# Graph network layer: edge scatter-sum, normalization, three-layer MLP, residual

A Trainium2 kernel in raw Bass, and a series of changes to it. Each change is traced through the code, then its result is given.

Edges come in groups of 512, and 14 groups form a node tile; the tensor engine multiplies edge rows in `raw` by one-hot windows made on the vector engine, collects the sums in `stage`, and adds the copies in `staged` into the banks of `agg_ps` at offsets loaded from `offset_row`. The vector and GpSimd engines compute normalization statistics, the scalar engine normalizes and applies the activations, and the tensor engine runs three matmul layers, the first two with high and low parts. A branch, `general_path`, handles groups whose destinations do not fit their window. Every engine has a prologue and then the same `pipeline` of steps, in which tiles alternate between two buffer slots by parity. All cross-engine order comes from explicit semaphores; in the steps most awaited counts are functions of the tile index.

## The inputs

The reference program's inputs, by name, type and shape:

~~~text
x: float32 [12500, 128]
src: int32 [200000]
dst: int32 [200000]
edge_attr_48: float32 [200000, 48]
L0_gnn_W1: float32 [176, 256]
L0_gnn_b1: float32 [256]
L0_gnn_W2: float32 [256, 256]
L0_gnn_b2: float32 [256]
L0_gnn_W3: float32 [256, 128]
L0_gnn_b3: float32 [128]
~~~

## The kernel

This version passes the check below. Parts that the changes do not touch are left out, as marked.

~~~python
from contextlib import ExitStack
import concourse.bass as bass
from concourse import mybir
ALU = mybir.AluOpType
ACT = mybir.ActivationFunctionType
AX = mybir.AxisListType
F32 = mybir.dt.float32
F32R = mybir.dt.float32r
I32 = mybir.dt.int32
def gnn_kernel(nc, x, dst, edge_attr, W1, b1, W2, b2, W3, b3, out):
    N, D = x.shape
    E, ED = edge_attr.shape
    HID = W1.shape[1]
    P = 128
    M = HID // P
    EPS = 1e-5
    PER = 4
    GROUP = P * PER
    NG = -(-E // GROUP)
    TAIL_P = (E - (NG - 1) * GROUP) // PER
    NPG = GROUP * N // E
    GPT = 14
    HALF = GPT // 2
    TILE = NPG * GPT
    TP = TILE // PER
    NT = -(-N // TILE)
    LAST_P = (N - (NT - 1) * TILE) // PER
    BANK = 512
    OVER = BANK - TILE
    WINDOW = 42
    REACH = (WINDOW - 1) / 2
    EARLY = 3
    SLACK = EARLY * NPG
    ROWS = 4
    FULL_ROWS = NG // P
    LAST_G = NG - FULL_ROWS * P
    FAR = float(1 << 20)
    ROW2 = 64
    MAGIC = 1.5 * 2.0 ** 23
    assert N * GROUP == NPG * E and E % PER == 0 and N % PER == 0
    PAIRS = GPT // 2
    STAGED = PAIRS * WINDOW
    assert WINDOW <= OVER and FULL_ROWS == ROWS - 1
    LOOP_FIRST, LOOP_END = 4, 22
    WARM0, WARM1 = 10, 6
    STEPS = NT + 2
    def groups_of(i, half):
        g0 = i * GPT + half * HALF if isinstance(i, int) else 0
        n = min(HALF, NG - g0)
        return n, min(n, NG - 1 - g0)
    def nodes_p(t):
        return LAST_P if isinstance(t, int) and t == NT - 1 else TP
    with ExitStack() as ctx:
        def sb(name, shape, dt=F32):
            return ctx.enter_context(nc.sbuf_tensor(name, shape, dt))
        def ps(name, shape, dt=F32):
            return ctx.enter_context(nc.psum_tensor(name, shape, dt))
        def sem(name):
            return ctx.enter_context(nc.semaphore(name))
# ... lines 60 to 72 left out
        one = sb("one", [P, 1])
        window_i = sb("window_i", [P, WINDOW], I32)
        window = sb("window", [P, WINDOW])
        minus_half = sb("minus_half", [P, PER])
        dst_rows = sb("dst_rows", [P, ROWS, GROUP], I32)
        rel_rows = sb("rel_rows", [P, ROWS, GROUP])
        farthest = sb("farthest", [P, ROWS])
        centre_i = sb("centre_i", [P, ROWS], I32)
        first_i = sb("first_i", [P, ROWS], I32)
        g = {n: sb("g_" + n, [P, ROWS]) for n in (
            "base", "middle", "minus_middle", "centre", "tilet", "tile", "tile_half", "pair", "parity",
            "begin", "in_tile", "at_centre", "other", "if_before", "if_behind", "from_centre",
            "drift", "place", "before", "behind", "moved1", "moved2", "moved3", "ok1", "ok2", "ok3",
            "valid", "invalid", "far", "chosen", "placed", "shift")}
        rel = sb("rel", [P, NG, PER])
        offset_row = sb("offset_row", [1, ROWS * P], I32)
        any_invalid = sb("any_invalid", [1, 1], I32)
        raw = sb("raw", [P, 4, HALF, PER, ED])
        onehot = sb("onehot", [P, 4, HALF * PER, WINDOW])
        staged = sb("staged", [ROW2 + ED, 2, PAIRS, WINDOW])
        agg_carry = sb("agg_carry", [ED, NT * TILE + OVER])
        POOL_ZEROS = 2 * TILE
        ACT_ZEROS = (POOL_ZEROS, 14 * TILE, 25 * TILE, NT * TILE + OVER)
        gen_onehot = onehot[:, 2:4].rearrange("p s e w -> p (s e w)")[:, 0:PER * TILE].rearrange(
            "p (j n) -> p j n", j=PER)
        x_t = sb("x_t", [P, 2, PER, D])
        stats = sb("stats", [P, PER, 6])
        meanvar = sb("meanvar", [P, 2, PER, 2])
# ... lines 101 to 118 left out
        w1e_in = load_w[0:ROW2 + ED, (M + 1) * HID:(M + 2) * HID]
        gen_rel = h[:, :, :].rearrange("p m n -> p (m n)")[:, 0:NG * PER].rearrange(
            "p (g j) -> p g j", j=PER)
        tile_cols = xn[:, 1].rearrange("p q d -> p (q d)")[:, 0:TILE]
        tile_i = resid[:, 1].rearrange("p q d -> p (q d)")[:, 0:TILE].bitcast(I32)
        gen_raw = resid[:, 0].rearrange("p q d -> p (q d)")[:, 0:PER * ED].rearrange("p (j d) -> p j d", j=PER)
        gen_cols = sb("gen_cols", [P, PER])
# ... lines 126 to 133 left out
        def rows_turned(c, banks=row_banks):
            return banks[c][:, 0:PER * (P if c < FULL_ROWS else LAST_G)].rearrange("p (j r) -> p j r", j=PER)
# ... lines 136 to 196 left out
        def wait(eng, s, count):
            if isinstance(count, int) and count <= 0:
                return
            eng.wait_ge(s, count)
        def pipeline(eng, step):
            for i in range(1, LOOP_FIRST):
                step(i, i % 2)
            with eng.Fori(LOOP_FIRST, LOOP_END, 2) as i:
                for u in range(2):
                    step(i + u, u)
            for i in range(LOOP_END, STEPS):
                step(i, i % 2)
        def where_invalid(eng, engine_type, body):
            eng.wait_ge(s_off, 1)
            _, (flag,) = nc.values_load_multi_w_load_instructions(
                any_invalid[0:1, 0:1], engines=[engine_type], min_val=0, max_val=NG,
                skip_runtime_bounds_check_because="it counts groups")
            with eng.If(flag):
                body()
        def has(i, lag, count):
            return not isinstance(i, int) or 0 <= i - lag < count
        def slot_turn(i, parity):
            return (i - parity) // 2 + 1
        @block.sync
        def _(sp):
# ... lines 222 to 224 left out
            last_rows = dst[d0:d0 + (LAST_G - 1) * GROUP].rearrange("(r e) -> r e", e=GROUP)
            def load_edges(i, parity, half):
                n, full = groups_of(i, half)
                slot = 2 * parity + half
                wait(sp, s_summed, 2 * (i - 2) + half + 1)
                e0 = (i * GPT + half * HALF) * GROUP
                sp.dma_start(raw[:, slot, 0:full].rearrange("p g j d -> p g (j d)"),
                             edge_attr[bass.ds(e0, full * GROUP), :].rearrange(
                                 "(g p j) d -> p g (j d)", p=P, j=PER)).then_inc(s_edges[slot], 16)
                if full < n:
                    sp.dma_start(raw[0:TAIL_P, slot, full].rearrange("p j d -> p (j d)"),
                                 edge_attr[E - TAIL_P * PER:E, :].rearrange(
                                     "(p j) d -> p (j d)", j=PER)).then_inc(s_edges[slot], 16)
            def load_x(t, parity):
                wait(sp, s_plain, t - 1)
                np_ = nodes_p(t)
                of = x[bass.ds(t * TILE, np_ * PER), :].rearrange("(q p) d -> p q d", q=PER)
                for a, b in ([(0, TP)] if np_ == TP else [(0, 96), (96, np_)]):
                    sp.dma_start(x_t[a:b, parity], of[a:b]).then_inc(s_x[parity], 16)
            def store(t, parity):
                sp.wait_ge(s_out, t + 1)
                np_ = nodes_p(t)
                to = out[bass.ds(t * TILE, np_ * PER), :].rearrange("(q p) d -> p q d", q=PER)
                for a, b in ([(0, TP)] if np_ == TP else [(0, 96), (96, np_)]):
                    sp.dma_start(to[a:b], out_t[a:b, parity]).then_inc(s_stored[parity], 16)
            sp.dma_start(first_i[:, 0:FULL_ROWS], rows[:, :, 0], allow_slow_non_contiguous=True).then_inc(s_first, 16)
            sp.dma_start(dst_rows[:, 0, :], rows[:, 0, :]).then_inc(s_dst0, 16)
            sp.dma_start(first_i[0:LAST_G - 1, FULL_ROWS:ROWS], last_rows[:, 0:1],
                         allow_slow_non_contiguous=True).then_inc(s_first, 16)
            sp.dma_start(first_i[LAST_G - 1:LAST_G, FULL_ROWS:ROWS],
                         dst[E - n:E - n + 1].rearrange("(r e) -> r e", r=1)).then_inc(s_first, 16)
            load_edges(0, 0, 0)
            sp.dma_start(dst_rows[:, 1:FULL_ROWS, :], rows[:, 1:FULL_ROWS, :]).then_inc(s_dst, 16)
            sp.dma_start(dst_rows[0:LAST_G - 1, FULL_ROWS, :], last_rows).then_inc(s_dst, 16)
            sp.dma_start(dst_rows[LAST_G - 1:LAST_G, FULL_ROWS, 0:n],
                         dst[E - n:E].rearrange("(r e) -> r e", r=1)).then_inc(s_dst, 16)
            sp.dma_start(dst_rows[LAST_G - 1:LAST_G, FULL_ROWS, n:GROUP],
                         dst[E - (GROUP - n):E].rearrange("(r e) -> r e", r=1)).then_inc(s_dst, 16)
            load_edges(0, 0, 1)
            load_x(0, 0)
            load_edges(1, 1, 0)
            sp.dma_start(w2_in, W2.rearrange("(m p) n -> p m n", p=P)).then_inc(s_weights, 16)
            sp.dma_start(w1x_in, W1[0:D, :]).then_inc(s_weights, 16)
            for a in (0, ROW2):
                sp.dma_start(w1e_in[a:a + ED, :], W1[D:D + ED, :]).then_inc(s_weights, 16)
            load_edges(1, 1, 1)
            sp.dma_start(b1c[:, :], b1.rearrange("(m p) -> p m", p=P), allow_slow_non_contiguous=True).then_inc(s_const, 16)
            sp.dma_start(b2c[:, :], b2.rearrange("(m p) -> p m", p=P), allow_slow_non_contiguous=True).then_inc(s_const, 16)
            sp.dma_start(b3r[:, :], b3.rearrange("(r n) -> r n", r=1).broadcast_to([P, D])).then_inc(s_const, 16)
            sp.dma_start(w3[:, :, :], W3.rearrange("(m p) n -> p m n", p=P)).then_inc(s_const, 16)
            load_x(1, 1)
            for t in (2, 3):
                for half in range(2):
                    load_edges(t, t % 2, half)
            def general_loads():
                def load(gr, rows):
                    sp.dma_start(gen_raw[0:rows].rearrange("p j d -> p (j d)"),
                                 edge_attr[bass.ds(gr * GROUP, rows * PER), :].rearrange(
                                     "(p j) d -> p (j d)", j=PER)).then_inc(s_gen_raw, 16)
                load(0, P)
                with sp.Fori(1, NG - 1) as gr:
                    sp.wait_ge(s_gen_sum, gr * NT)
                    load(gr, P)
                sp.wait_ge(s_gen_sum, (NG - 1) * NT)
                load(NG - 1, TAIL_P)
            where_invalid(sp, mybir.EngineType.SP, general_loads)
            def step(i, parity):
                if has(i, -3, NT):
                    load_edges(i + 3, 1 - parity, 0)
                if has(i, -1, NT):
                    load_x(i + 1, 1 - parity)
                if has(i, -3, NT):
                    load_edges(i + 3, 1 - parity, 1)
                if has(i, 2, NT):
                    store(i - 2, parity)
            pipeline(sp, step)
            sp.wait_ge(s_stored[0], 16 * (NT // 2))
            sp.wait_ge(s_stored[1], 16 * (NT // 2 + 1))
        WEIGHTS, CONSTS = 16 * 4, 16 * 4
        @block.gpsimd
        def _(pool):
            pool.iota(window_i[:, :], pattern=[[1, WINDOW]], base=0, channel_multiplier=0).then_inc(s_pool_const, 1)
            pool.iota(centre_i[:, :], pattern=[[NPG * P, ROWS]], base=0,
                      channel_multiplier=NPG).then_inc(s_pool_const, 1)
            pool.memset(zeros[:, :], 0.0).then_inc(s_pool_const, 1)
            pool.memset(ones, 1.0).then_inc(s_pool_const, 1)
            pool.wait_ge(s_pool_const, 4)
            pool.affine_select(out=ident[:, :], in_=ones, compare_op=ALU.is_equal, fill=0.0, base=0,
                               pattern=[[-1, P]], channel_multiplier=1).then_inc(s_pool_const, 1)
            pool.memset(one[:, :], 1.0).then_inc(s_pool_const, 1)
            pool.memset(minus_half[:, :], -0.5).then_inc(s_pool_const, 1)
            pool.memset(agg_hilo[:, :].bitcast(F32), 0.0).then_inc(s_pool_zero, 1)
            pool.memset(w1e_hi[:, :].bitcast(F32), 0.0).then_inc(s_pool_zero, 1)
            pool.memset(w1e_lo[:, :].bitcast(F32), 0.0).then_inc(s_pool_zero, 1)
            pool.memset(agg_carry[:, 0:POOL_ZEROS], 0.0).then_inc(s_carry0, 1)
            def rstd_of(i, parity):
                np_ = nodes_p(i)
                pool.wait_ge(s_eps, i + 1)
                wait(pool, s_xn, i - 1)
                wait(pool, s_nmr, i - 1)
                pool.tensor_tensor(rstd[0:np_, parity], vareps[0:np_, :], minus_half[0:np_, :],
                                   ALU.pow).then_inc(s_rstd, 1)
            def step(i, parity):
                if has(i, 0, NT):
                    rstd_of(i, parity)
            pool.wait_ge(s_pool_const, 7)
            rstd_of(0, 0)
            pool.iota(tile_i[:, :], pattern=[[1, TILE]], base=0, channel_multiplier=0).then_inc(s_pool_zero, 1)
            pipeline(pool, step)
        @block.scalar
        def _(act):
            def clear_bank(k):
                act.activation(agg_ps[0:ED, k, :], zeros[0:ED, :].broadcast_to([ED, BANK]),
                               ACT.Copy).then_inc(s_clear, 1)
            act.wait_ge(s_pool_const, 3)
            act.activation(silu_try[:, :], zeros[:, :], ACT.Silu)
            def clear_carry(k):
                a, b = ACT_ZEROS[k:k + 2]
                act.activation(agg_carry[:, a:b], zeros[0:ED, :].broadcast_to([ED, b - a]),
                               ACT.Copy).then_inc(s_carry0_act, 1)
            def rel_of(c):
                n = P if c < FULL_ROWS else LAST_G
                act.wait_ge(s_relT, c + 1)
                act.activation(rel[:, c * P:c * P + n, :], rows_turned(c).rearrange("p j r -> p r j"),
                               ACT.Copy).then_inc(s_rel, 1)
            def stage_sums(t, parity):
# ... lines 351 to 353 left out
                act.activation(staged[:, parity].rearrange("d k w -> d (k w)"), stage[0:ROW2 + ED, 0:STAGED],
                               ACT.Copy).then_inc(s_staged, 1)
            act.activation(stage[:, :], zeros[:, :].broadcast_to([P, BANK]), ACT.Copy).then_inc(s_stage_clear, 1)
            for k in range(2):
# ... lines 358 to 381 left out
            def relu(t):
                n = PER * nodes_p(t)
                act.wait_ge(s_tp, t + 1)
                wait(act, s_z1, M * t)
                act.activation(hT_hi[:, 0:n], tp[:, 0:n], ACT.Relu).then_inc(s_hT, 1)
            def split_agg(t):
                n = PER * nodes_p(t)
                act.wait_ge(s_agg, t + 1)
                wait(act, s_z1, M * t)
                act.activation(agg_hilo[0:ED, 0:n], agg[:, 0:n], ACT.Copy).then_inc(s_agg_hi, 1)
# ... lines 392 to 408 left out
            def step(i, parity):
                if has(i, 1, NT):
                    relu(i - 1)
                if isinstance(i, int) and i == 1:
                    clear_carry(2)
                if has(i, 1, NT):
                    split_agg(i - 1)
                if has(i, 1, NT - 2):
                    act.wait_ge(s_carried, i)
                    clear_bank(1 - parity)
                if has(i, 2, NT):
                    activate2(i - 2)
                if has(i, 1, NT):
                    activate1(i - 1)
                if has(i, 0, NT):
                    normalize(i, parity)
                if has(i, -1, NT):
                    stage_sums(i + 1, 1 - parity)
# ... lines 427 to 430 left out
        def _(dve):
# ... lines 432 to 462 left out
            def rows_of(c):
                r = P if c < FULL_ROWS else LAST_G
                dve.tensor_scalar(rel_rows[0:r, c, :], dst_rows[0:r, c, :], g["middle"][0:r, c:c + 1], None,
                                  ALU.subtract).then_inc(s_relrow, 1)
            def reduce_of(r, c):
                return dve.tensor_reduce(farthest[0:r, c], rel_rows[0:r, c, :], AX.X, ALU.max,
                                         apply_absolute_value=True)
# ... lines 470 to 488 left out
            dve.tensor_scalar(rel_rows[:, 0, :], rel_rows[:, 0, :], g["far"][:, 0:1], None,
                              ALU.add).then_inc(s_relrow, 1)
            def load_stats(i, parity):
                np_ = nodes_p(i)
                dve.wait_ge(s_x[parity], 16 * slot_turn(i, parity) + (16 if np_ != TP else 0))
                wait(dve, s_eps, i)
                wait(dve, s_nmr, i - 1)
                for q in range(PER):
                    st = dve.bn_stats(stats[0:np_, q, :], x_t[0:np_, parity, q, :])
                st.then_inc(s_stats, 1)
            def aggregate_stats(i, parity):
                np_ = nodes_p(i)
                for q in range(PER):
                    mv = dve.bn_aggr(meanvar[0:np_, parity, q, :], stats[0:np_, q, :])
                mv.then_inc(s_mv, 1)
                dve.wait_ge(s_mv, i + 1)
                wait(dve, s_rstd, i)
                dve.tensor_scalar(vareps[0:np_, :], meanvar[0:np_, parity, :, 1], EPS, None,
                                  ALU.add).then_inc(s_eps, 1)
            def shift_of_norm(i, parity):
                np_ = nodes_p(i)
                dve.wait_ge(s_rstd, i + 1)
                wait(dve, s_xn, i - 1)
                dve.scalar_tensor_tensor(nmr[0:np_, parity], meanvar[0:np_, parity, :, 0], -1.0,
                                         rstd[0:np_, parity], ALU.mult, ALU.mult).then_inc(s_nmr, 1)
            def onehot_of(i, parity, half):
                n, _ = groups_of(i, half)
                slot = 2 * parity + half
                cols = rel[:, :, :].rearrange("p g j -> p (g j)")[
                    :, bass.ds((i * GPT + half * HALF) * PER, n * PER)]
                return dve.tensor_tensor(onehot[:, slot, 0:n * PER, :],
                                         window[:, :].unsqueeze(1).broadcast_to([P, n * PER, WINDOW]),
                                         cols.unsqueeze(2).broadcast_to([P, n * PER, WINDOW]), ALU.is_equal)
            def make_onehot(i, parity, half):
                wait(dve, s_summed, 2 * (i - 2) + half + 1)
                onehot_of(i, parity, half).then_inc(s_onehot, 1)
            def weights_lo():
                dve.wait_ge(s_w_hi, 4)
                dve.wait_ge(s_pool_zero, 4)
                for lo, whole, hi in (
                        (w2_lo[:, :, :].rearrange("p m n -> p (m n)"), w2_in.rearrange("p m n -> p (m n)"),
                         w2_hi[:, :, :].rearrange("p m n -> p (m n)")),
                        (w1x_lo[:, :], w1x_in, w1x_hi[:, :]),
                        (w1e_lo[0:ED, :], w1e_in[0:ED, :], w1e_hi[0:ED, :])):
                    dve.tensor_tensor(lo, whole, hi.bitcast(F32), ALU.subtract).then_inc(s_w_lo, 1)
            dve.wait_ge(s_small0T, 1)
            dve.tensor_copy(offset_row[:, 0:P], z3[0:1, 0, :]).then_inc(s_off0, 1)
            dve.wait_ge(s_rel, 1)
            make_onehot(0, 0, 0)
            make_onehot(0, 0, 1)
            dve.wait_ge(s_dst, 64)
            for c in range(1, ROWS):
                rows_of(c)
            dve.wait_ge(s_relrow, ROWS)
            link(reduce_of(P, slice(1, FULL_ROWS)), reduce_of(LAST_G, slice(FULL_ROWS, ROWS)))
            link(dve.scalar_tensor_tensor(g["valid"][:, 1:ROWS], farthest[:, 1:ROWS], REACH, g["ok3"][:, 1:ROWS],
                                          ALU.is_le, ALU.mult))
            link(dve.tensor_tensor(g["chosen"][:, 1:ROWS], g["moved3"][:, 1:ROWS], g["valid"][:, 1:ROWS], ALU.mult),
                 dve.tensor_scalar(g["invalid"][:, :], g["valid"][:, :], -1.0, 1.0, ALU.mult, ALU.add))
            dve.tensor_tensor(g["placed"][:, 1:ROWS], g["chosen"][:, 1:ROWS], g["at_centre"][:, 1:ROWS],
                              ALU.add).then_inc(s_small, 1)
            make_onehot(1, 1, 0)
            load_stats(0, 0)
            dve.wait_ge(s_stats, 1)
            aggregate_stats(0, 0)
            make_onehot(1, 1, 1)
            shift_of_norm(0, 0)
            dve.wait_ge(s_smallT, 1)
            dve.tensor_copy(offset_row[:, P:], z3[0:1, 1:ROWS, :].rearrange("p q d -> p (q d)"))
            dve.tensor_reduce(any_invalid[:, :], invalid_sum, AX.X, ALU.max).then_inc(s_off, 1)
            weights_lo()
            dve.wait_ge(s_rel, ROWS)
            for half in range(2):
                make_onehot(2, 0, half)
            def general_path():
                chain = [0]
                def step_of(ins):
                    chain[0] += 1
                    ins.then_inc(s_gen_chain, 1)
                    dve.wait_ge(s_gen_chain, chain[0])
                def turn(rounds, into, shift, sign):
                    for c in range(ROWS):
                        r = P if c < FULL_ROWS else LAST_G
                        dve.tensor_scalar(rel_rows[0:r, c, :], dst_rows[0:r, c, :], shift[0:r, c:c + 1], None,
                                          sign).then_inc(s_gen_rows, 1)
                    dve.wait_ge(s_gen_relT, ROWS * (rounds + 1))
                    for c in range(ROWS):
                        r = P if c < FULL_ROWS else LAST_G
                        ins = dve.tensor_copy(into[:, c * P:c * P + r, :],
                                              rows_turned(c, gen_row_banks).rearrange("p j r -> p r j"))
                    step_of(ins)
                dve.wait_ge(s_relT, ROWS)
                step_of(dve.tensor_scalar(g["ok1"][:, :], g["valid"][:, :], FAR, None, ALU.mult))
                step_of(dve.scalar_tensor_tensor(g["shift"][:, :], g["invalid"][:, :], FAR, g["middle"][:, :],
                                                 ALU.mult, ALU.add))
                dve.wait_ge(s_pool_zero, 4)
                step_of(dve.tensor_copy(tile_cols, tile_i))
                dve.wait_ge(s_carry0, 1)
                dve.wait_ge(s_carry0_act, len(ACT_ZEROS) - 1)
                turn(0, gen_rel, g["ok1"], ALU.add)
                dve.wait_ge(s_onehot, 6)
                turn(1, rel, g["shift"], ALU.subtract)
                dve.wait_ge(s_summed, 4)
                before = chain[0]
                def group(gr):
                    dve.tensor_copy(gen_cols[:, :], gen_rel[:, bass.ds(gr, 1), :].rearrange(
                        "p g j -> p (g j)")).then_inc(s_gen_chain, 1)
                    with dve.Fori(0, NT) as n:
                        dve.wait_ge(s_gen_chain, gr * (2 * NT + 1) + 2 * n + 1 + before)
                        for j in range(PER):
                            ins = dve.tensor_scalar(gen_onehot[:, j, :], tile_cols[:, :], gen_cols[:, j:j + 1], None,
                                                    ALU.is_equal)
                        ins.then_inc(s_gen_onehot, 1)
                        dve.wait_ge(s_gen_sum, gr * NT + n + 1)
                        into = agg_carry[0:ED, bass.ds(n * TILE, TILE)]
                        dve.tensor_tensor(into, z3[0:ED, :, :].rearrange("p q d -> p (q d)")[:, 0:TILE], into,
                                          ALU.add).then_inc(s_gen_chain, 1)
                        dve.wait_ge(s_gen_onehot, gr * NT + n + 1)
                        dve.tensor_scalar(gen_cols[:, :], gen_cols[:, :], -float(TILE), None,
                                          ALU.add).then_inc(s_gen_chain, 1)
                    dve.wait_ge(s_gen_chain, gr * (2 * NT + 1) + 2 * NT + 1 + before)
                with dve.Fori(0, NG) as gr:
                    group(gr)
            where_invalid(dve, mybir.EngineType.DVE, general_path)
            def carry_over(t, parity):
                n = PER * nodes_p(t)
                if isinstance(t, int) and t == NT - 1:
                    dve.wait_ge(s_placed, NT)
                else:
                    dve.wait_ge(s_closed, t + 1)
                dve.wait_ge(s_carry0, 1)
                dve.wait_ge(s_carry0_act, len(ACT_ZEROS) - 1)
                wait(dve, s_carried, t)
                wait(dve, s_agg_lo, t)
                dve.tensor_tensor(agg[:, 0:n], agg_ps[0:ED, parity, 0:n],
                                  agg_carry[:, bass.ds(t * TILE, n)], ALU.add).then_inc(s_agg, 1)
                if has(t, 0, NT - 1):
                    over = agg_carry[:, bass.ds((t + 1) * TILE, OVER)]
                    dve.tensor_tensor(over, agg_ps[0:ED, parity, TILE:BANK], over,
                                      ALU.add).then_inc(s_carried, 1)
            def agg_lo(t):
                n = PER * nodes_p(t)
                dve.wait_ge(s_agg_hi, t + 1)
                dve.tensor_tensor(agg_hilo[ROW2:ROW2 + ED, 0:n], agg[:, 0:n], agg_hilo[0:ED, 0:n].bitcast(F32),
                                  ALU.subtract).then_inc(s_agg_lo, 1)
            def relu_lo(t):
                n = PER * nodes_p(t)
                dve.wait_ge(s_hT, t + 1)
                wait(dve, s_z1, M * t)
                dve.scalar_tensor_tensor(hT_lo[:, 0:n], tp[:, 0:n], 0.0, hT_hi[:, 0:n].bitcast(F32),
                                         ALU.max, ALU.subtract).then_inc(s_hT_lo, 1)
            def h1_lo_part(t, m):
                n = PER * nodes_p(t)
                dve.wait_ge(s_h1_hi, M * t + m + 1)
                wait(dve, s_z2, M * t)
                dve.tensor_tensor(h1_lo[:, m, 0:n], h1[:, m, 0:n], h1_hi[:, m, 0:n].bitcast(F32),
                                  ALU.subtract).then_inc(s_h1_lo, 1)
            def add_x(t, parity):
                np_ = nodes_p(t)
                dve.wait_ge(s_xn, t + 1)
                wait(dve, s_out, t - 1)
                dve.scalar_tensor_tensor(resid[0:np_, parity].rearrange("p q d -> p (q d)"),
                                         xn[0:np_, parity].rearrange("p q d -> p (q d)"), 0.0,
                                         x_t[0:np_, parity].rearrange("p q d -> p (q d)"),
                                         ALU.max, ALU.add).then_inc(s_plain, 1)
            def add_b3(t, parity):
                np_ = nodes_p(t)
                dve.wait_ge(s_plain, t + 1)
                if isinstance(t, int) and t == 0:
                    dve.wait_ge(s_const, CONSTS)
                dve.tensor_tensor(resid[0:np_, parity], resid[0:np_, parity],
                                  b3r[0:np_, :].unsqueeze(1).broadcast_to([np_, PER, D]),
                                  ALU.add).then_inc(s_resid, 1)
            def finish(t, parity):
                np_ = nodes_p(t)
                dve.wait_ge(s_z3, t + 1)
                dve.wait_ge(s_resid, t + 1)
                wait(dve, s_stored[parity], 16 * (slot_turn(t, parity) - 1))
                dve.tensor_tensor(out_t[0:np_, parity], z3[0:np_, :, :], resid[0:np_, parity],
                                  ALU.add).then_inc(s_out, 1)
            def step(i, parity):
                if has(i, 1, NT):
                    relu_lo(i - 1)
                    carry_over(i - 1, 1 - parity)
                if has(i, 0, NT):
                    load_stats(i, parity)
                    dve.wait_ge(s_stats, i + 1)
                if has(i, 1, NT):
                    agg_lo(i - 1)
                if has(i, 0, NT):
                    aggregate_stats(i, parity)
                if has(i, -2, NT):
                    make_onehot(i + 2, parity, 0)
                if has(i, 0, NT):
                    shift_of_norm(i, parity)
                if has(i, 1, NT):
                    h1_lo_part(i - 1, 0)
                    add_x(i - 1, 1 - parity)
                    h1_lo_part(i - 1, 1)
                if has(i, -2, NT):
                    make_onehot(i + 2, parity, 1)
                if has(i, 1, NT):
                    add_b3(i - 1, 1 - parity)
                if has(i, 2, NT):
                    finish(i - 2, parity)
            pipeline(dve, step)
        @block.tensor
        def _(pe):
            pe.wait_ge(s_pool_const, 6)
            n_groups = [P] * FULL_ROWS + [LAST_G]
            def turn_rows(c):
                r = n_groups[c]
                pe.wait_ge(s_relrow, c + 1)
                for j in range(PER):
                    tr = pe.transpose(rows_turned(c)[:, j, :],
                                      rel_rows[0:r, c, :].rearrange("r (p j) -> r j p", j=PER)[:, j, :],
                                      ident[0:r, 0:r])
                tr.then_inc(s_relT, 1)
            for _ in range(WARM0):
                pe.matmul(tp[:, 0:P], ident[:, :], ident[:, :], start=True, stop=True)
            pe.wait_ge(s_small0, 1)
            pe.matmul(z3[0:1, 0, :], g["placed"][:, 0:1], ident[:, :], start=True, stop=True).then_inc(s_small0T, 1)
            turn_rows(0)
            for k in range(WARM1):
                pe.matmul(tp[:, 0:P], ident[:, :], ident[:, :], start=True, stop=True)
            def general_path():
                pe.wait_ge(s_staged, 2)
                for rounds in range(2):
                    for c, r in enumerate(n_groups):
                        pe.wait_ge(s_gen_rows, ROWS * rounds + c + 1)
                        for j in range(PER):
                            tr = pe.transpose(rows_turned(c, gen_row_banks)[:, j, :],
                                              rel_rows[0:r, c, :].rearrange("r (p j) -> r j p", j=PER)[:, j, :],
                                              ident[0:r, 0:r])
                        tr.then_inc(s_gen_relT, 1)
                def group(gr, rows):
                    with pe.Fori(0, NT) as n:
                        pe.wait_ge(s_gen_raw, (gr + 1) * 16)
                        pe.wait_ge(s_gen_onehot, gr * NT + n + 1)
                        for j in range(PER):
                            mm = pe.matmul(z3[0:ED, :, :].rearrange("p q d -> p (q d)")[:, 0:TILE],
                                           gen_raw[0:rows, j, :], gen_onehot[0:rows, j, :],
                                           start=(j == 0), stop=(j == PER - 1))
                        mm.then_inc(s_gen_sum, 1)
                with pe.Fori(0, NG - 1) as gr:
                    group(gr, P)
                group(NG - 1, TAIL_P)
            def batch_of(b):
                t = isinstance(b, int)
                first = 0 if t and b == 0 else -EARLY
                last = sum(groups_of(b, half)[0] for half in range(2)) if t and b == NT - 1 else GPT - EARLY
                return first, last
            def offsets_of(b):
                first, last = batch_of(b)
                _, offsets = nc.values_load_multi_w_load_instructions(
                    offset_row[0:1, bass.ds(b * GPT + first, last - first)], engines=[mybir.EngineType.PE],
                    min_val=0, max_val=2 * BANK - WINDOW,
                    skip_runtime_bounds_check_because="valid groups lie within SLACK of their tile")
                return offsets
            banks = agg_ps[:, :, :].rearrange("p k n -> p (k n)")
            pe.wait_ge(s_clear, 2)
            def sum_tile(i, parity):
                counts = [groups_of(i, half) for half in range(2)]
                total = sum(n for n, _ in counts)
                wait(pe, s_staged, i)
                for pair in range(PAIRS):
                    for k in (2 * pair, 2 * pair + 1):
                        n, full = counts[k // HALF]
                        slot = 2 * parity + k // HALF
                        if k % HALF == 0:
                            pe.wait_ge(s_edges[slot], 16 * slot_turn(i, parity) + (16 if full < n else 0))
                            pe.wait_ge(s_onehot, 2 * i + k // HALF + 1)
                    for j in range(PER):
                        for side in range(2):
                            half, k = divmod(2 * pair + side, HALF)
                            if 2 * pair + side < total:
                                rows = P if k < counts[half][1] else TAIL_P
                                at = ROW2 * side
                                mm = pe.matmul(stage[at:at + ED, pair * WINDOW:(pair + 1) * WINDOW],
                                               raw[0:rows, 2 * parity + half, k, j, :],
                                               onehot[0:rows, 2 * parity + half, k * PER + j, :],
                                               start=(pair == 0 and j == 0), stop=True, skip_group_check=True,
                                               tile_position=(0, at))
                                if 2 * pair + side == HALF - 1 and j == PER - 1:
                                    mm.then_inc(s_summed, 1)
                mm.then_inc(s_summed, 1)
            def place_batch(b, parity, offsets):
                first, last = batch_of(b)
                pe.wait_ge(s_staged, b + 1)
                wait(pe, s_clear, b + 1)
                for offset, k in zip(offsets, range(first, last)):
                    group = k % GPT
                    at = ROW2 * (group % 2)
                    mm = pe.matmul(banks[0:ED, bass.ds(offset, WINDOW)], ident[0:ROW2 + ED, at:at + ED],
                                   staged[:, parity if k >= 0 else 1 - parity, group // 2, :],
                                   start=False, stop=True, skip_group_check=True)
                    if k == EARLY - 1 and has(b, 1, NT):
                        mm.then_inc(s_closed, 1)
                mm.then_inc(s_placed, 1)
            def transposes(t, parity):
                np_ = nodes_p(t)
                pe.wait_ge(s_xn, t + 1)
                wait(pe, s_hT_lo, t)
                for q in range(PER):
                    tr = pe.transpose(tp[:, q * np_:(q + 1) * np_], xn[0:np_, parity, q, :],
                                      ident[0:np_, 0:np_])
                tr.then_inc(s_tp, 1)
            def layer1(t):
# ... lines 797 to 803 left out
                for m in range(M):
# ... lines 805 to 812 left out
                    pe.matmul(z[:, m, 0:n], w1e_lo[:, cols], agg_hilo[:, 0:n],
                              start=False, stop=True).then_inc(s_z1, 1)
            def layer2(t):
                n = PER * nodes_p(t)
                pe.wait_ge(s_h1, M * t + M)
                for m in range(M):
                    cols = slice(m * P, (m + 1) * P)
                    for k in range(M):
                        pe.wait_ge(s_h1_hi, M * t + k + 1)
                        pe.matmul(z[:, m, 0:n], w2_hi[:, k, cols], h1_hi[:, k, 0:n], start=(k == 0), stop=False)
                        pe.matmul(z[:, m, 0:n], w2_lo[:, k, cols], h1_hi[:, k, 0:n], start=False, stop=False)
                    for k in range(M):
                        pe.wait_ge(s_h1_lo, M * t + k + 1)
                        mm = pe.matmul(z[:, m, 0:n], w2_hi[:, k, cols], h1_lo[:, k, 0:n],
                                       start=False, stop=(k == M - 1))
                    mm.then_inc(s_z2, 1)
            def layer3(t):
                np_ = nodes_p(t)
                wait(pe, s_out, t)
                pe.wait_ge(s_h2, M * t + M)
                for q in range(PER):
                    for k in range(M):
                        mm = pe.matmul(z3[0:np_, q, :], h2[:, k, q * np_:(q + 1) * np_],
                                       w3[:, k, :], start=(k == 0), stop=(k == M - 1))
                mm.then_inc(s_z3, 1)
            def step(i, parity):
                if has(i, 1, NT):
                    layer1(i - 1)
                if has(i, -1, NT):
                    offsets = offsets_of(i + 1)
                    sum_tile(i + 1, 1 - parity)
                if has(i, 2, NT):
                    layer3(i - 2)
                if has(i, 0, NT):
                    transposes(i, parity)
                if has(i, -1, NT):
                    place_batch(i + 1, 1 - parity, offsets)
                if has(i, 1, NT):
                    layer2(i - 1)
            pe.wait_ge(s_stage_clear, 1)
            sum_tile(0, 0)
            pe.wait_ge(s_off0, 1)
            for c in range(1, ROWS):
                turn_rows(c)
            pe.wait_ge(s_small, 1)
            pe.wait_ge(s_rel, ROWS)
            for c in range(1, ROWS):
                pe.matmul(z3[0:1, c, :], g["placed"][:, c:c + 1], ident[:, :], start=True, stop=True)
            for c in range(FULL_ROWS):
                pe.matmul(invalid_sum[:, 0:1], g["invalid"][:, c:c + 1], one[:, :],
                          start=(c == 0), stop=(c == FULL_ROWS - 1))
            pe.matmul(invalid_sum[:, 1:2], g["invalid"][0:LAST_G, FULL_ROWS:ROWS], one[0:LAST_G, :],
                      start=True, stop=True, skip_group_check=True).then_inc(s_smallT, 1)
            sum_tile(1, 1)
            transposes(0, 0)
            first_offsets = offsets_of(0)
            offsets = offsets_of(1)
            where_invalid(pe, mybir.EngineType.PE, general_path)
            place_batch(0, 0, first_offsets)
            place_batch(1, 1, offsets)
            pipeline(pe, step)
_INS = ["x", "dst", "edge_attr_48", "L0_gnn_W1", "L0_gnn_b1", "L0_gnn_W2", "L0_gnn_b2", "L0_gnn_W3", "L0_gnn_b3"]
def kernel(**inputs):
    import numpy as _np
    import concourse.bacc as _bacc
    from concourse import mybir as _mybir
    from concourse.bass_utils import run_bass_kernel_spmd as _run
    nc = _bacc.Bacc("TRN2", target_bir_lowering=False, num_devices=1)
    arrays, args = {}, []
    for name in _INS:
        a = _np.ascontiguousarray(inputs[name])
        arrays[f"in_{name}_dram"] = a
        args.append(nc.dram_tensor(f"in_{name}_dram", a.shape, _mybir.dt.from_np(a.dtype), kind="ExternalInput").ap())
    out = nc.dram_tensor("out_0_dram", inputs["x"].shape, _mybir.dt.float32, kind="ExternalOutput").ap()
    gnn_kernel(nc, *args, out)
    r = _run(nc, [arrays], core_ids=[0])
    return r.results[0]["out_0_dram"]
~~~

## The check

Each version is built for the chip and then run in the instruction-level simulator with its race detector on. The run must end, and the outputs must be finite and agree with the reference within bounds. A version can fail by a data race (a PSUM bank conflict among them), a semaphore race, a deadlock, NaN or inf, wrong values, a read of memory that it has not written, or a refusal by the build. The simulator fills memory that was never written with NaN and refuses most reads of bytes that still belong to an earlier tile.

## Change 1, to the kernel above

~~~diff
--- before.py
+++ after.py
@@ -38,6 +38,7 @@
     ROW2 = 64
     MAGIC = 1.5 * 2.0 ** 23
     assert N * GROUP == NPG * E and E % PER == 0 and N % PER == 0
+    SLOT = 16
     PAIRS = GPT // 2
     STAGED = PAIRS * WINDOW
     assert WINDOW <= OVER and FULL_ROWS == ROWS - 1
@@ -85,7 +86,7 @@
             "drift", "place", "before", "behind", "moved1", "moved2", "moved3", "ok1", "ok2", "ok3",
             "valid", "invalid", "far", "chosen", "placed", "shift")}
         rel = sb("rel", [P, NG, PER])
-        offset_row = sb("offset_row", [1, ROWS * P], I32)
+        offset_row = sb("offset_row", [1, NT * SLOT], I32)
         any_invalid = sb("any_invalid", [1, 1], I32)
         raw = sb("raw", [P, 4, HALF, PER, ED])
         onehot = sb("onehot", [P, 4, HALF * PER, WINDOW])
@@ -325,11 +326,12 @@
                 pool.tensor_tensor(rstd[0:np_, parity], vareps[0:np_, :], minus_half[0:np_, :],
                                    ALU.pow).then_inc(s_rstd, 1)
             def step(i, parity):
-                if has(i, 0, NT):
-                    rstd_of(i, parity)
+                if has(i, -1, NT):
+                    rstd_of(i + 1, 1 - parity)
             pool.wait_ge(s_pool_const, 7)
             rstd_of(0, 0)
             pool.iota(tile_i[:, :], pattern=[[1, TILE]], base=0, channel_multiplier=0).then_inc(s_pool_zero, 1)
+            rstd_of(1, 1)
             pipeline(pool, step)
         @block.scalar
         def _(act):
@@ -532,7 +534,17 @@
                         (w1e_lo[0:ED, :], w1e_in[0:ED, :], w1e_hi[0:ED, :])):
                     dve.tensor_tensor(lo, whole, hi.bitcast(F32), ALU.subtract).then_inc(s_w_lo, 1)
             dve.wait_ge(s_small0T, 1)
-            dve.tensor_copy(offset_row[:, 0:P], z3[0:1, 0, :]).then_inc(s_off0, 1)
+            place_row = z3[0:1, :, :].rearrange("p q d -> p (q d)")
+            def offsets_into(b, first, last, many=1):
+                g0 = b * GPT - EARLY + first
+                into = offset_row[:, b * SLOT:(b + many) * SLOT].rearrange("p (b k) -> p b k", k=SLOT)[:, :, first:last]
+                return dve.tensor_copy(into, place_row[:, g0:g0 + many * (last - first)].rearrange(
+                    "p (b k) -> p b k", b=many))
+            FULL0 = (P + EARLY) // GPT
+            REST0 = (P + EARLY) % GPT
+            offsets_into(0, EARLY, GPT)
+            offsets_into(1, 0, GPT, FULL0 - 1)
+            offsets_into(FULL0, 0, REST0).then_inc(s_off0, 1)
             dve.wait_ge(s_rel, 1)
             make_onehot(0, 0, 0)
             make_onehot(0, 0, 1)
@@ -554,12 +566,18 @@
             make_onehot(1, 1, 1)
             shift_of_norm(0, 0)
             dve.wait_ge(s_smallT, 1)
-            dve.tensor_copy(offset_row[:, P:], z3[0:1, 1:ROWS, :].rearrange("p q d -> p (q d)"))
+            offsets_into(FULL0, REST0, GPT)
+            offsets_into(FULL0 + 1, 0, GPT, NT - 2 - FULL0)
+            offsets_into(NT - 1, 0, NG + EARLY - (NT - 1) * GPT)
             dve.tensor_reduce(any_invalid[:, :], invalid_sum, AX.X, ALU.max).then_inc(s_off, 1)
             weights_lo()
             dve.wait_ge(s_rel, ROWS)
+            load_stats(1, 1)
+            dve.wait_ge(s_stats, 2)
+            aggregate_stats(1, 1)
             for half in range(2):
                 make_onehot(2, 0, half)
+            shift_of_norm(1, 1)
             def general_path():
                 chain = [0]
                 def step_of(ins):
@@ -668,27 +686,26 @@
                                   ALU.add).then_inc(s_out, 1)
             def step(i, parity):
                 if has(i, 1, NT):
+                    add_x(i - 1, 1 - parity)
+                    carry_over(i - 1, 1 - parity)
                     relu_lo(i - 1)
-                    carry_over(i - 1, 1 - parity)
-                if has(i, 0, NT):
-                    load_stats(i, parity)
-                    dve.wait_ge(s_stats, i + 1)
-                if has(i, 1, NT):
                     agg_lo(i - 1)
-                if has(i, 0, NT):
-                    aggregate_stats(i, parity)
                 if has(i, -2, NT):
                     make_onehot(i + 2, parity, 0)
-                if has(i, 0, NT):
-                    shift_of_norm(i, parity)
+                if has(i, -1, NT):
+                    load_stats(i + 1, 1 - parity)
+                    dve.wait_ge(s_stats, i + 2)
+                if has(i, 1, NT):
+                    add_b3(i - 1, 1 - parity)
+                if has(i, -1, NT):
+                    aggregate_stats(i + 1, 1 - parity)
                 if has(i, 1, NT):
                     h1_lo_part(i - 1, 0)
-                    add_x(i - 1, 1 - parity)
                     h1_lo_part(i - 1, 1)
                 if has(i, -2, NT):
                     make_onehot(i + 2, parity, 1)
-                if has(i, 1, NT):
-                    add_b3(i - 1, 1 - parity)
+                if has(i, -1, NT):
+                    shift_of_norm(i + 1, 1 - parity)
                 if has(i, 2, NT):
                     finish(i - 2, parity)
             pipeline(dve, step)
@@ -741,7 +758,7 @@
             def offsets_of(b):
                 first, last = batch_of(b)
                 _, offsets = nc.values_load_multi_w_load_instructions(
-                    offset_row[0:1, bass.ds(b * GPT + first, last - first)], engines=[mybir.EngineType.PE],
+                    offset_row[0:1, bass.ds(b * SLOT + (first + EARLY), last - first)], engines=[mybir.EngineType.PE],
                     min_val=0, max_val=2 * BANK - WINDOW,
                     skip_runtime_bounds_check_because="valid groups lie within SLACK of their tile")
                 return offsets
~~~

The change gives each tile a 16-entry slot in `offset_row`, runs the normalization statistics one tile ahead on the vector and GpSimd engines, and reorders the vector engine's step. Two things are to be checked: whether every slot entry `offsets_of` loads is the one `offsets_into` wrote for that group, and whether the waits around `rstd_of`, `load_stats` and `shift_of_norm` keep `x_t`, `vareps` and `nmr` ordered without a cycle.

`FULL0` is 131 // 14 = 9 and `REST0` is 5. `offsets_into(0, EARLY, GPT)` puts groups 0 to 10 in entries 3 to 13 of slot 0; the next call fills slots 1 to 8 with groups 11 to 122, the third puts 123 to 127 in slot 9. After `s_smallT` the rest continue from group 128. `offsets_of(b)` starts at entry 3 for tile 0 and at 16b otherwise, where group 14b - 3 was written. Tiles 0 and 1 load after `s_off0`, later ones after `s_off`.

In step i, `add_x(i - 1, 1 - parity)` raises `s_plain` to i, freeing `x_t` for `load_x(i + 1, ...)` before `load_stats` waits for that tile. The half-0 edge load queued ahead of that `load_x` awaits `sum_tile(i + 1, ...)`, which follows `layer1(i - 1)`; the `relu_lo` and `agg_lo` that feed that layer stand ahead of `load_stats`. `aggregate_stats` rewrites `vareps` after `s_rstd` reaches i + 1 and raises `s_eps` to i + 2 for `rstd_of(i + 1, ...)`. `shift_of_norm(i + 1, ...)` awaits `s_rstd` at i + 2 from that call; otherwise the two need only `s_xn` and `s_nmr` at i, from tile i - 1. In the prologue, the iota giving `s_pool_zero` 4 to `weights_lo` precedes `rstd_of(1, 1)`, so no circle forms.

Verdict: it passes the check.

Result: the version passed the check.

## Change 2, to the kernel above

~~~diff
--- before.py
+++ after.py
@@ -712,7 +712,6 @@
             for k in range(WARM1):
                 pe.matmul(tp[:, 0:P], ident[:, :], ident[:, :], start=True, stop=True)
             def general_path():
-                pe.wait_ge(s_staged, 2)
                 for rounds in range(2):
                     for c, r in enumerate(n_groups):
                         pe.wait_ge(s_gen_rows, ROWS * rounds + c + 1)
~~~

The change removes the tensor engine's wait for `s_staged` to reach 2 at the start of its `general_path`. Two things are to be checked: whether the first `s_gen_rows` increment can come only after `stage_sums` has read `stage` for the first two tiles, and whether `place_batch` still reads `staged` only after its own waits on `s_staged`.

The first `s_gen_rows` increment is in `turn(0, gen_rel, g["ok1"], ALU.add)`, behind `dve.wait_ge(s_carry0_act, len(ACT_ZEROS) - 1)`. `ACT_ZEROS` holds four bounds, so that count is 3 and includes `clear_carry(2)`, which the scalar engine issues in step 1. Right after it comes `split_agg(0)`, which needs `s_agg` at 1; that needs `s_closed` from `place_batch(1, 1, offsets)`, which needs `s_staged` at 2. As `stage_sums` in step 1 is for tile 2, the first two calls must stand ahead of `clear_carry(2)` on this strict-FIFO engine. Both have therefore read `stage` before `s_gen_rows` rises, and the tensor engine still awaits `s_gen_rows` before each transpose.

`place_batch` begins with `pe.wait_ge(s_staged, b + 1)`, so tile 0 waits for 1 and tile 1 for 2 whether or not the branch is entered. Its negative k values read the other parity, the tile before, which the same count covers. `sum_tile(2, ...)` separately waits for 2 before overwriting `stage`.

Verdict: it passes the check.

Result: the version passed the check.

## Change 3, to the kernel above

~~~diff
--- before.py
+++ after.py
@@ -558,8 +558,12 @@
             dve.tensor_reduce(any_invalid[:, :], invalid_sum, AX.X, ALU.max).then_inc(s_off, 1)
             weights_lo()
             dve.wait_ge(s_rel, ROWS)
+            load_stats(1, 1)
+            dve.wait_ge(s_stats, 2)
+            aggregate_stats(1, 1)
             for half in range(2):
                 make_onehot(2, 0, half)
+            shift_of_norm(1, 1)
             def general_path():
                 chain = [0]
                 def step_of(ins):
~~~

The change adds `load_stats`, `aggregate_stats` and `shift_of_norm` for tile 1 to the vector engine's prologue and leaves its pipelined step as it was. Two things are to be checked: whether the counts of `s_stats`, `s_mv`, `s_eps` and `s_nmr` still match the tile each wait names, and whether every write of `vareps` and `nmr` is ordered against `rstd_of` and `normalize`.

After tile 0 the counts of `s_stats`, `s_mv`, `s_eps` and `s_nmr` are 1. The new prologue calls work on tile 1 under waits that match, and leave all four at 2. The step is unchanged, so step 1 has `load_stats(i, parity)` with i = 1 again: four `bn_stats` rewrite `stats`, and the last one will raise `s_stats` to 3. The next line, `dve.wait_ge(s_stats, i + 1)`, asks for 2, which the prologue already supplied. `agg_lo(0)` waits only on `s_agg_hi`, raised through `carry_over`'s earlier write of `agg`. `aggregate_stats(i, parity)` then reads `stats` with nothing ordering it after those `bn_stats`. The VectorE page says that the DRAIN after each op does not make a same-engine read after write safe, and with no wait on these `bn_stats` and no explicit drain between, this read races.

The second place is faulty too. The repeated `aggregate_stats` raises `s_eps` to 3 with tile 1's `vareps`, and `rstd_of(2, 0)` accepts that count as tile 2's. That write follows the `bn_aggr` in the vector engine's order, so the unordered read of `stats` is met first.

Verdict: it fails with a data race.

Result: the version failed with a data race.

~~~text
RaceCondition: Single-core race (core 0)
READ(stats) without proper synchronization with prior op WRITE(stats) which is DVE instruction #77, but this READ is only synchronized with DVE instructions through #75.
Prior Instruction I-1068 : DVE BNStats wait:S[vareps_ready]>=1 out=[dt.float32@stats_set:[[24, 112], [1, 6]]] in=[dt.float32@x_t_set+512:[[1024, 112], [1, 128]]] 
Current Instruction I-1075 : DVE BNStatsAggregate out=[dt.float32@meanvar_set+8:[[16, 112], [1, 2]]] in=[dt.float32@stats_set:[[24, 112], [1, 6]]] 
~~~

## Change 4, on top of change 1

~~~diff
--- before.py
+++ after.py
@@ -290,12 +290,11 @@
                 load(NG - 1, TAIL_P)
             where_invalid(sp, mybir.EngineType.SP, general_loads)
             def step(i, parity):
-                if has(i, -3, NT):
-                    load_edges(i + 3, 1 - parity, 0)
                 if has(i, -1, NT):
                     load_x(i + 1, 1 - parity)
-                if has(i, -3, NT):
-                    load_edges(i + 3, 1 - parity, 1)
+                for half in range(2):
+                    if has(i, -3, NT):
+                        load_edges(i + 3, 1 - parity, half)
                 if has(i, 2, NT):
                     store(i - 2, parity)
             pipeline(sp, step)
~~~

The change makes the sync engine's step issue `load_x` for the next tile first and then both `load_edges` calls in a loop over the halves. Two things are to be checked: whether `add_x` can raise `s_plain` to the count `load_x` awaits while the edge loads sit behind it, and whether the later `load_edges` calls still reach `raw` in time for `sum_tile` without a circular wait.

`load_x(i + 1, 1 - parity)` waits for `s_plain` at i. In the version it starts from, `add_x(i - 1, 1 - parity)` opens the vector engine's step i; it needs `s_xn` at i, from `normalize` of tile i - 1, and `s_out` at i - 2. That last count comes from `finish(i - 3, ...)` in step i - 1, behind `layer3(i - 3)`, which the tensor engine issues after `sum_tile` of tile i. Edges of tile i were queued in the sync engine's step i - 3 or its prologue. Nothing on this path uses tile i + 3, so the edge loads behind `load_x` do not hold it up.

`load_edges(i + 3, 1 - parity, half)` needs `s_summed` at 2i + 3 and then 2i + 4. Both come from `sum_tile(i + 1, 1 - parity)` in the tensor engine's step i, which reads edges queued in sync step i - 2 or the prologue and one-hots made in vector step i - 1 or the prologue. The loaded rows are first read by `sum_tile` of tile i + 3 in step i + 2, behind its `s_edges` wait. The waits in front of these loads lead to earlier tiles.

Verdict: it passes the check.

Result: the version passed the check.

## Change 5, on top of change 4

~~~diff
--- before.py
+++ after.py
@@ -703,8 +703,8 @@
                     h1_lo_part(i - 1, 1)
                 if has(i, -2, NT):
                     make_onehot(i + 2, parity, 1)
-                if has(i, -1, NT):
-                    shift_of_norm(i + 1, 1 - parity)
+                if has(i, 1, NT):
+                    add_b3(i - 1, 1 - parity)
                 if has(i, 2, NT):
                     finish(i - 2, parity)
             pipeline(dve, step)
@@ -757,7 +757,7 @@
             def offsets_of(b):
                 first, last = batch_of(b)
                 _, offsets = nc.values_load_multi_w_load_instructions(
-                    offset_row[0:1, bass.ds(b * SLOT + (first + EARLY), last - first)], engines=[mybir.EngineType.PE],
+                    offset_row[0:1, bass.ds(b * GPT + first, last - first)], engines=[mybir.EngineType.PE],
                     min_val=0, max_val=2 * BANK - WINDOW,
                     skip_runtime_bounds_check_because="valid groups lie within SLACK of their tile")
                 return offsets
~~~

The change replaces the `shift_of_norm` call near the end of the vector engine's step with an `add_b3` call, and makes `offsets_of` index `offset_row` by `GPT` rather than `SLOT`. Two things are to be checked: whether `s_nmr` reaches every count that its waiters need, and whether the `offset_row` entries loaded for a batch are those `offsets_into` wrote for it.

The prologue's `shift_of_norm(0, 0)` and `shift_of_norm(1, 1)` raise `s_nmr` to 2, and the step now holds no further call. Its `load_stats(i + 1, 1 - parity)` waits for `s_nmr` at i, so at step 3 it needs 3 and could never pass. The added `add_b3(i - 1, 1 - parity)` also adds the bias to `resid` a second time.

These faults lie behind the second place. `offsets_into(0, EARLY, GPT)` writes entries 3 to 13 of slot 0, and the next call starts at entry 16, so entries 0 to 2 of `offset_row` are written by nobody. `first_offsets = offsets_of(0)` has first = 0 and last = 11, and `bass.ds(b * GPT + first, last - first)` names entries 0 to 10. Three of the eleven were never written. This load stands in the tensor engine's prologue before `place_batch(1, 1, offsets)`, which alone raises `s_closed` to 1. The vector engine's `carry_over(0, ...)` in step 1 waits for that count, so neither the second `add_b3` nor the stuck `s_nmr` wait can be reached before the unwritten entries are read.

Verdict: it reads memory that it has not written, or goes out of bounds.

Result: the version read memory that it had not written, or went out of bounds.

~~~text
RuntimeError: Attempt to read data for sbuf tensor offset_row (id: 61) accessed memory that's partially uninitialized
~~~
